# Pacing of the embedding-row gathers on the GpSimd queue, with a scratch tile in SBUF

A Trainium2 kernel in raw Bass, reviewed for correctness before it was run.

## The reference

~~~python
import numpy as np
import jax
import jax.numpy as jnp
def _softmax(x, axis=-1):
    return jax.nn.softmax(x, axis=axis)
def _gelu(x):
    return jax.nn.gelu(x, approximate=True)
def _silu(x):
    return jax.nn.silu(x)
def _sigmoid(x):
    return jax.nn.sigmoid(x)
def _layernorm(x, axis=-1, eps=1e-05):
    m = jnp.mean(x, axis=axis, keepdims=True)
    v = jnp.var(x, axis=axis, keepdims=True)
    return (x - m) / jnp.sqrt(v + eps)
def _scatter_add(tgt, idx, src, axis=0):
    return tgt.at[idx].add(src)
def _segment_sum(src, seg, n):
    return jax.ops.segment_sum(src, seg, n)
kernel_name = 'mk_dlrm_tower_d1_rec_r8_db6373'
def setup_inputs(seed: int=0):
    np.random.seed(seed)
    _w = jnp.asarray
    def _rec_inputs():
        import jax
        import jax.numpy as jnp
        _tk = jax.random.key(seed)
        dense_ctx = jax.random.normal(jax.random.fold_in(_tk, 190), (2048, 16), jnp.float32)
        ids = jnp.stack([jax.random.randint(jax.random.fold_in(_tk, 200 + f), (2048,), 0, v, jnp.int32) for f, v in enumerate([1000, 12500, 1250, 1250, 12500, 125000, 125000, 125000, 12500, 1250, 1000, 12500, 12500, 12500, 125000, 125000, 1250, 125000, 12500, 12500, 12500, 12500, 1250, 1250, 1000, 12500, 12500, 1250, 1250, 12500, 1000, 12500, 12500, 12500, 1000, 12500, 1250, 1250, 1000, 1000])], axis=1)
        tbl_0 = 0.05 * jax.random.normal(jax.random.fold_in(_tk, 500 + 0), (1000, 32), jnp.float32)
        tbl_1 = 0.05 * jax.random.normal(jax.random.fold_in(_tk, 500 + 1), (12500, 32), jnp.float32)
        tbl_2 = 0.05 * jax.random.normal(jax.random.fold_in(_tk, 500 + 2), (1250, 32), jnp.float32)
        tbl_3 = 0.05 * jax.random.normal(jax.random.fold_in(_tk, 500 + 3), (1250, 32), jnp.float32)
        tbl_4 = 0.05 * jax.random.normal(jax.random.fold_in(_tk, 500 + 4), (12500, 32), jnp.float32)
        tbl_5 = 0.05 * jax.random.normal(jax.random.fold_in(_tk, 500 + 5), (125000, 32), jnp.float32)
        tbl_6 = 0.05 * jax.random.normal(jax.random.fold_in(_tk, 500 + 6), (125000, 32), jnp.float32)
        tbl_7 = 0.05 * jax.random.normal(jax.random.fold_in(_tk, 500 + 7), (125000, 32), jnp.float32)
        tbl_8 = 0.05 * jax.random.normal(jax.random.fold_in(_tk, 500 + 8), (12500, 32), jnp.float32)
        tbl_9 = 0.05 * jax.random.normal(jax.random.fold_in(_tk, 500 + 9), (1250, 32), jnp.float32)
        tbl_10 = 0.05 * jax.random.normal(jax.random.fold_in(_tk, 500 + 10), (1000, 32), jnp.float32)
        tbl_11 = 0.05 * jax.random.normal(jax.random.fold_in(_tk, 500 + 11), (12500, 32), jnp.float32)
        tbl_12 = 0.05 * jax.random.normal(jax.random.fold_in(_tk, 500 + 12), (12500, 32), jnp.float32)
        tbl_13 = 0.05 * jax.random.normal(jax.random.fold_in(_tk, 500 + 13), (12500, 32), jnp.float32)
        tbl_14 = 0.05 * jax.random.normal(jax.random.fold_in(_tk, 500 + 14), (125000, 32), jnp.float32)
        tbl_15 = 0.05 * jax.random.normal(jax.random.fold_in(_tk, 500 + 15), (125000, 32), jnp.float32)
        tbl_16 = 0.05 * jax.random.normal(jax.random.fold_in(_tk, 500 + 16), (1250, 32), jnp.float32)
        tbl_17 = 0.05 * jax.random.normal(jax.random.fold_in(_tk, 500 + 17), (125000, 32), jnp.float32)
        tbl_18 = 0.05 * jax.random.normal(jax.random.fold_in(_tk, 500 + 18), (12500, 32), jnp.float32)
        tbl_19 = 0.05 * jax.random.normal(jax.random.fold_in(_tk, 500 + 19), (12500, 32), jnp.float32)
        tbl_20 = 0.05 * jax.random.normal(jax.random.fold_in(_tk, 500 + 20), (12500, 32), jnp.float32)
        tbl_21 = 0.05 * jax.random.normal(jax.random.fold_in(_tk, 500 + 21), (12500, 32), jnp.float32)
        tbl_22 = 0.05 * jax.random.normal(jax.random.fold_in(_tk, 500 + 22), (1250, 32), jnp.float32)
        tbl_23 = 0.05 * jax.random.normal(jax.random.fold_in(_tk, 500 + 23), (1250, 32), jnp.float32)
        tbl_24 = 0.05 * jax.random.normal(jax.random.fold_in(_tk, 500 + 24), (1000, 32), jnp.float32)
        tbl_25 = 0.05 * jax.random.normal(jax.random.fold_in(_tk, 500 + 25), (12500, 32), jnp.float32)
        tbl_26 = 0.05 * jax.random.normal(jax.random.fold_in(_tk, 500 + 26), (12500, 32), jnp.float32)
        tbl_27 = 0.05 * jax.random.normal(jax.random.fold_in(_tk, 500 + 27), (1250, 32), jnp.float32)
        tbl_28 = 0.05 * jax.random.normal(jax.random.fold_in(_tk, 500 + 28), (1250, 32), jnp.float32)
        tbl_29 = 0.05 * jax.random.normal(jax.random.fold_in(_tk, 500 + 29), (12500, 32), jnp.float32)
        tbl_30 = 0.05 * jax.random.normal(jax.random.fold_in(_tk, 500 + 30), (1000, 32), jnp.float32)
        tbl_31 = 0.05 * jax.random.normal(jax.random.fold_in(_tk, 500 + 31), (12500, 32), jnp.float32)
        tbl_32 = 0.05 * jax.random.normal(jax.random.fold_in(_tk, 500 + 32), (12500, 32), jnp.float32)
        tbl_33 = 0.05 * jax.random.normal(jax.random.fold_in(_tk, 500 + 33), (12500, 32), jnp.float32)
        tbl_34 = 0.05 * jax.random.normal(jax.random.fold_in(_tk, 500 + 34), (1000, 32), jnp.float32)
        tbl_35 = 0.05 * jax.random.normal(jax.random.fold_in(_tk, 500 + 35), (12500, 32), jnp.float32)
        tbl_36 = 0.05 * jax.random.normal(jax.random.fold_in(_tk, 500 + 36), (1250, 32), jnp.float32)
        tbl_37 = 0.05 * jax.random.normal(jax.random.fold_in(_tk, 500 + 37), (1250, 32), jnp.float32)
        tbl_38 = 0.05 * jax.random.normal(jax.random.fold_in(_tk, 500 + 38), (1000, 32), jnp.float32)
        tbl_39 = 0.05 * jax.random.normal(jax.random.fold_in(_tk, 500 + 39), (1000, 32), jnp.float32)
        _rk = jax.random.fold_in(_tk, 7)
        W_top1 = 0.0354441 * jax.random.normal(jax.random.fold_in(_tk, 801), (796, 512), jnp.float32)
        W_top2 = 0.0441942 * jax.random.normal(jax.random.fold_in(_tk, 802), (512, 256), jnp.float32)
        W_top3 = 0.0625 * jax.random.normal(jax.random.fold_in(_tk, 803), (256, 1), jnp.float32)
        b_top1 = jnp.zeros((512,), jnp.float32)
        b_top2 = jnp.zeros((256,), jnp.float32)
        return (dense_ctx, ids, tbl_0, tbl_1, tbl_2, tbl_3, tbl_4, tbl_5, tbl_6, tbl_7, tbl_8, tbl_9, tbl_10, tbl_11, tbl_12, tbl_13, tbl_14, tbl_15, tbl_16, tbl_17, tbl_18, tbl_19, tbl_20, tbl_21, tbl_22, tbl_23, tbl_24, tbl_25, tbl_26, tbl_27, tbl_28, tbl_29, tbl_30, tbl_31, tbl_32, tbl_33, tbl_34, tbl_35, tbl_36, tbl_37, tbl_38, tbl_39, W_top1, b_top1, W_top2, b_top2, W_top3)
    dense_ctx, ids, tbl_0, tbl_1, tbl_2, tbl_3, tbl_4, tbl_5, tbl_6, tbl_7, tbl_8, tbl_9, tbl_10, tbl_11, tbl_12, tbl_13, tbl_14, tbl_15, tbl_16, tbl_17, tbl_18, tbl_19, tbl_20, tbl_21, tbl_22, tbl_23, tbl_24, tbl_25, tbl_26, tbl_27, tbl_28, tbl_29, tbl_30, tbl_31, tbl_32, tbl_33, tbl_34, tbl_35, tbl_36, tbl_37, tbl_38, tbl_39, W_top1, b_top1, W_top2, b_top2, W_top3 = _rec_inputs()
    def _L0_rec_setup():
        import jax, jax.numpy as jnp
        import numpy as np
        NUM_FIELDS = 40
        EMBED_DIM = 32
        BATCH = 512
        NUM_PAIRS = NUM_FIELDS * (NUM_FIELDS - 1) // 2
        key = jax.random.key(seed)
        k1, k2 = jax.random.split(key)
        inputs = jax.random.normal(k1, (BATCH, NUM_FIELDS, EMBED_DIM), dtype=jnp.float32)
        std = (2.0 / (EMBED_DIM + EMBED_DIM)) ** 0.5
        bilinear_matrices = jax.random.normal(k2, (NUM_PAIRS, EMBED_DIM, EMBED_DIM), dtype=jnp.float32) * std
        return {'inputs': inputs, 'bilinear_matrices': bilinear_matrices}
    _L0_rec_all = _L0_rec_setup()
    _L0_rec_in = {k: v for k, v in _L0_rec_all.items() if k in ('bilinear_matrices',)}
    del _L0_rec_all
    return {'dense_ctx': dense_ctx, 'ids': ids, 'tbl_0': tbl_0, 'tbl_1': tbl_1, 'tbl_2': tbl_2, 'tbl_3': tbl_3, 'tbl_4': tbl_4, 'tbl_5': tbl_5, 'tbl_6': tbl_6, 'tbl_7': tbl_7, 'tbl_8': tbl_8, 'tbl_9': tbl_9, 'tbl_10': tbl_10, 'tbl_11': tbl_11, 'tbl_12': tbl_12, 'tbl_13': tbl_13, 'tbl_14': tbl_14, 'tbl_15': tbl_15, 'tbl_16': tbl_16, 'tbl_17': tbl_17, 'tbl_18': tbl_18, 'tbl_19': tbl_19, 'tbl_20': tbl_20, 'tbl_21': tbl_21, 'tbl_22': tbl_22, 'tbl_23': tbl_23, 'tbl_24': tbl_24, 'tbl_25': tbl_25, 'tbl_26': tbl_26, 'tbl_27': tbl_27, 'tbl_28': tbl_28, 'tbl_29': tbl_29, 'tbl_30': tbl_30, 'tbl_31': tbl_31, 'tbl_32': tbl_32, 'tbl_33': tbl_33, 'tbl_34': tbl_34, 'tbl_35': tbl_35, 'tbl_36': tbl_36, 'tbl_37': tbl_37, 'tbl_38': tbl_38, 'tbl_39': tbl_39, 'W_top1': W_top1, 'b_top1': b_top1, 'W_top2': W_top2, 'b_top2': b_top2, 'W_top3': W_top3, 'L0_rec_bilinear_matrices': _L0_rec_in['bilinear_matrices']}
def reference(dense_ctx, ids, tbl_0, tbl_1, tbl_2, tbl_3, tbl_4, tbl_5, tbl_6, tbl_7, tbl_8, tbl_9, tbl_10, tbl_11, tbl_12, tbl_13, tbl_14, tbl_15, tbl_16, tbl_17, tbl_18, tbl_19, tbl_20, tbl_21, tbl_22, tbl_23, tbl_24, tbl_25, tbl_26, tbl_27, tbl_28, tbl_29, tbl_30, tbl_31, tbl_32, tbl_33, tbl_34, tbl_35, tbl_36, tbl_37, tbl_38, tbl_39, W_top1, b_top1, W_top2, b_top2, W_top3, L0_rec_bilinear_matrices):
    import jax
    import jax.numpy as jnp
    def _L0_rec_ref(inputs, bilinear_matrices):
        import jax, jax.numpy as jnp
        import numpy as np
        NUM_FIELDS = 40
        EMBED_DIM = 32
        BATCH = 512
        NUM_PAIRS = NUM_FIELDS * (NUM_FIELDS - 1) // 2
        num_fields = inputs.shape[1]
        iidx, jidx = jnp.triu_indices(num_fields, k=1)
        xi = inputs[:, iidx, :]
        xj = inputs[:, jidx, :]
        out = jnp.einsum('bpd,pde,bpe->bp', xi, bilinear_matrices, xj)
        return out
    e = jnp.stack([tbl_0[ids[:, 0]], tbl_1[ids[:, 1]], tbl_2[ids[:, 2]], tbl_3[ids[:, 3]], tbl_4[ids[:, 4]], tbl_5[ids[:, 5]], tbl_6[ids[:, 6]], tbl_7[ids[:, 7]], tbl_8[ids[:, 8]], tbl_9[ids[:, 9]], tbl_10[ids[:, 10]], tbl_11[ids[:, 11]], tbl_12[ids[:, 12]], tbl_13[ids[:, 13]], tbl_14[ids[:, 14]], tbl_15[ids[:, 15]], tbl_16[ids[:, 16]], tbl_17[ids[:, 17]], tbl_18[ids[:, 18]], tbl_19[ids[:, 19]], tbl_20[ids[:, 20]], tbl_21[ids[:, 21]], tbl_22[ids[:, 22]], tbl_23[ids[:, 23]], tbl_24[ids[:, 24]], tbl_25[ids[:, 25]], tbl_26[ids[:, 26]], tbl_27[ids[:, 27]], tbl_28[ids[:, 28]], tbl_29[ids[:, 29]], tbl_30[ids[:, 30]], tbl_31[ids[:, 31]], tbl_32[ids[:, 32]], tbl_33[ids[:, 33]], tbl_34[ids[:, 34]], tbl_35[ids[:, 35]], tbl_36[ids[:, 36]], tbl_37[ids[:, 37]], tbl_38[ids[:, 38]], tbl_39[ids[:, 39]]], axis=1)
    z = _L0_rec_ref(e, L0_rec_bilinear_matrices)
    z = z.reshape(z.shape[0], -1)
    h = jnp.concatenate([z, dense_ctx], axis=1)
    h = jnp.maximum(h @ W_top1 + b_top1, 0.0)
    h = jnp.maximum(h @ W_top2 + b_top2, 0.0)
    y = h @ W_top3
    return y
_drawn_inputs = setup_inputs
def setup_inputs(seed=0):
    import zlib
    import numpy as np
    out = dict(_drawn_inputs(seed))
    spreads = {'b_top1': (0.0, 0.1), 'b_top2': (0.0, 0.1)}
    factors = {'tbl_0': 3.629,
     'tbl_1': 3.32,
     'tbl_2': 3.452,
     'tbl_3': 3.023,
     'tbl_4': 3.279,
     'tbl_5': 3.19,
     'tbl_6': 3.509,
     'tbl_7': 3.327,
     'tbl_8': 3.081,
     'tbl_9': 2.975,
     'tbl_10': 3.212,
     'tbl_11': 3.587,
     'tbl_12': 3.003,
     'tbl_13': 3.224,
     'tbl_14': 3.284,
     'tbl_15': 3.447,
     'tbl_16': 3.212,
     'tbl_17': 3.227,
     'tbl_18': 3.57,
     'tbl_19': 3.265,
     'tbl_20': 3.078,
     'tbl_21': 3.327,
     'tbl_22': 3.225,
     'tbl_23': 2.947,
     'tbl_24': 3.389,
     'tbl_25': 3.482,
     'tbl_26': 3.159,
     'tbl_27': 3.455,
     'tbl_28': 3.283,
     'tbl_29': 3.203,
     'tbl_30': 3.255,
     'tbl_31': 3.001,
     'tbl_32': 3.357,
     'tbl_33': 3.225,
     'tbl_34': 3.27,
     'tbl_35': 3.161,
     'tbl_36': 3.48,
     'tbl_37': 3.331,
     'tbl_38': 3.479,
     'tbl_39': 3.096}
    for name, (base, spread) in spreads.items():
        noise = np.random.default_rng([zlib.crc32(name.encode()), seed]).standard_normal(out[name].shape)
        drawn = base * np.exp(spread * noise) if base else spread * noise
        out[name] = jnp.asarray(drawn.astype(out[name].dtype))
    for name, factor in factors.items():
        out[name] = (out[name] * factor).astype(out[name].dtype)
    return out
~~~

## The kernel before

This version passed the check below.

Parts that the change does not touch are left out, as marked.

~~~python
import numpy as np
import concourse.bass as bass
import concourse.mybir as mybir
from contextlib import ExitStack
F32 = mybir.dt.float32
F16 = mybir.dt.float16
BF16 = mybir.dt.bfloat16
I32 = mybir.dt.int32
ALU = mybir.AluOpType
ACT = mybir.ActivationFunctionType
P = 128
FIELDS, DIM = 40, 32
BATCH, DENSE = 2048, 16
H1, H2 = 512, 256
CF = P // DIM
CHUNKS = FIELDS // CF
PAIRS = FIELDS * (FIELDS - 1) // 2
ROWS = [256, 512, 512, 512, 256]
OFF = [sum(ROWS[:o]) for o in range(len(ROWS))]
BLOCKS = len(ROWS)
NB = max(ROWS)
SUBS = NB // P
assert sum(ROWS) == BATCH
CHUNK_OF_STEP = [CHUNKS - 1 - c for c in range(CHUNKS)]
# ... lines 25 to 28 left out
UNITS = [u for a in CHUNK_OF_STEP for u in units_of(a)]
NU = len(UNITS)
FIRST_UNIT = {c: UNITS.index(units_of(a)[0]) for c, a in enumerate(CHUNK_OF_STEP) if units_of(a)}
UPT = 8
ZT = (NU + UPT - 1) // UPT
DENSE_SLOT = UPT - 1
# ... lines 35 to 44 left out
                js.remove(a)
                first += 1
            if js:
                runs.append((t, a, min(js), max(js), first))
    return runs
RUNS = slot_runs()
SLOT = {(a, J): slot + J - lo for _, a, lo, hi, slot in RUNS for J in range(lo, hi + 1)}
assert len(SLOT) == NU
CYCLES, FIRST_CYCLE = [], []
for _o in range(BLOCKS):
    _k = 0
    FIRST_CYCLE.append(len(CYCLES))
    while _k < NU:
        _ks = [_k]
        while (len(_ks) * ROWS[_o] < NB and _ks[-1] + 1 < NU and (_ks[-1] + 1) % UPT
               and UNITS[_ks[-1] + 1][0] == UNITS[_k][0]):
            _ks.append(_ks[-1] + 1)
        CYCLES.append((_o, _ks))
        _k += len(_ks)
G = len(CYCLES)
FIRST_CYCLE.append(G)
CYCLE_OF = {(o, k): g for g, (o, ks) in enumerate(CYCLES) for k in ks}
def pair(i, j):
    return i * (FIELDS - 1) - i * (i - 1) // 2 + (j - i - 1)
W_WIDTH = [P * len(units_of(a)) for a in CHUNK_OF_STEP]
W_START = [sum(W_WIDTH[:c]) for c in range(CHUNKS)]
W_COLS = sum(W_WIDTH)
def w_col(a, J):
    return W_START[CHUNK_OF_STEP.index(a)] + P * (J - a - (a % 2))
def back_pairs(a):
    return [(CF - 1 - f, CF - 1 - g, pair(CF * (a + 1) + f, CF * (a + 1) + g))
            for f in range(CF) for g in range(f + 1, CF)]
W_LOADS = [0 if a == CHUNKS - 1 else CF + (len(back_pairs(a)) if a % 2 == 0 else 0) for a in CHUNK_OF_STEP]
W1_LOADS = []
for _t, _a, _lo, _hi, _slot in RUNS:
    for _i in range(CF * _a, CF * _a + CF):
        _j = max(CF * _lo, _i + 1)
        if _j < CF * _hi + CF:
            W1_LOADS.append((_t, DIM * (_i - CF * _a) + CF * _slot + _j - CF * _lo, pair(_i, _j), CF * _hi + CF - _j))
    if _lo == _a:
        for _r, _q, _p in back_pairs(_a):
            W1_LOADS.append((_t, DIM * _r + CF * _slot + _q, _p, 1))
for _r in range(CF):
    W1_LOADS.append((ZT - 1, DIM * _r + CF * DENSE_SLOT, PAIRS + CF * _r, CF))
MLP_LOADS = len(W1_LOADS) + 4
KC, KP = 10, 125
GROUPS = [[36, 37, 38, 39], [0, 2, 3], [24, 9, 22, 23], [28, 30, 27]]
LOOKED = [f for fs in GROUPS for f in fs]
VOCAB = {36: 1250, 37: 1250, 38: 1000, 39: 1000, 0: 1000, 2: 1250, 3: 1250, 24: 1000, 9: 1250, 22: 1250, 23: 1250,
         28: 1250, 30: 1000, 27: 1250}
FIRST_LOOK = [0, 0, 1, 1]
SPLIT_ORDER = [0, 1, 3, 2]
SPLIT_AT = {1: 1, 3: 4, 2: 7}
def looks_of(o, J):
    return [q for q, fs in enumerate(GROUPS) if o >= FIRST_LOOK[q] and any(f // CF == J for f in fs)]
def gathered_fields(o, a):
    return [f for f in range(CF) if not any(CF * a + f in GROUPS[q] for q in looks_of(o, a))]
GATHERED = {(o, c): gathered_fields(o, a) for o in range(BLOCKS) for c, a in enumerate(CHUNK_OF_STEP)}
def pieces(fields):
    found = []
    for f in fields:
        J, q = f // CF, f % CF
        if found and found[-1][0] == J and found[-1][2] == q and found[-1][1] != 1:
            found[-1] = (J, found[-1][1], q + 1)
        else:
            found.append((J, q, q + 1))
    return found
RINGED = CHUNK_OF_STEP[1:-1]
MLP_DEPTH = [ZT] * (H1 // P) + [H1 // P] * (H2 // P) + [H2 // P]
RESULTS = len(MLP_DEPTH)
JOBS = [("look", 0, 0)]
MISC_AT = {g: [] for g in range(-1, G)}
def depth(job):
    return KC if job[0] == "look" else MLP_DEPTH[job[2]]
def place(jobs, first, last):
    weight = {job: 3 * NB if job[0] == "look" else 4 * ROWS[job[1]] for job in jobs}
    total = sum(weight[job] * depth(job) for job in jobs)
    done, at = 0, first - 1
    for job in jobs:
        JOBS.append(job)
        at += 1
        for i in range(depth(job)):
            at = max(at, first + done * (last - first) // total)
            MISC_AT[at].append(job + (i,))
            done += weight[job]
    assert at < last
def mlp_jobs(o, js=range(RESULTS)):
    return [("mlp", o, j) for j in js]
for _job, _first, _last in ((("look", 1, 0), 0, 4), (("look", 0, 1), 4, 8), (("look", 1, 3), 8, 13),
                            (("look", 1, 2), 13, FIRST_CYCLE[1])):
    place([_job], _first, _last)
for _o in range(1, BLOCKS):
    _mlp, _next = mlp_jobs(_o - 1), _o + 1 < BLOCKS
    place(_mlp[:2] + [("look", _o, 1)] + _mlp[2:4] + [("look", _o + 1, 0)] * _next + _mlp[4:]
          + [("look", _o + 1, 3), ("look", _o + 1, 2)] * _next, FIRST_CYCLE[_o], FIRST_CYCLE[_o + 1] - 1)
for _j in range(RESULTS):
    JOBS.append(("mlp", BLOCKS - 1, _j))
JOB = {job: n for n, job in enumerate(JOBS)}
JOB_PARTS = {job: depth(job) for job in JOBS}
LOOK_ORDER = [job[1:] for job in JOBS if job[0] == "look"]
LOOK_PART = {(o, q, k): n * KC + k for n, (o, q) in enumerate(LOOK_ORDER) for k in range(KC)}
assert all(LOOK_ORDER.index((o, q)) >= 0 for q in range(len(GROUPS)) for o in range(FIRST_LOOK[q], BLOCKS))
SPLIT = {q: n for n, q in enumerate(SPLIT_ORDER)}
TURN_AT = {g: [] for g in range(-2, G)}
for _o in range(BLOCKS):
    for _c in range(CHUNKS):
        if GATHERED[(_o, _c)]:
            TURN_AT[max(-2, CYCLE_OF[(_o, FIRST_UNIT[_c])] - (3 if _o else 2))].append((_o, _c))
TURNS = [t for g in range(-2, G) for t in TURN_AT[g]]
TURN = {t: n for n, t in enumerate(TURNS)}
FIRST_TURN = [min(n for n, t in enumerate(TURNS) if t[0] == o) for o in range(BLOCKS)]
TWINS = [(o, a) for o in range(BLOCKS) for a in CHUNK_OF_STEP if a % 2 == 0]
TWIN_CYCLE = [CYCLE_OF[(o, UNITS.index((a, a)))] for o, a in TWINS]
TWIN_AT = {g: [] for g in range(-2, G)}
MIX_AT = {g: [] for g in range(-2, G)}
def turn_cycle(o, J):
    return next((g for g in TURN_AT if (o, CHUNK_OF_STEP.index(J)) in TURN_AT[g]), -2)
for _n, (_o, _a) in enumerate(TWINS):
    _mix = max(turn_cycle(_o, _a), TWIN_CYCLE[_n] - 3)
    MIX_AT[_mix].append(_n)
    TWIN_AT[min(_mix, max(turn_cycle(_o, _a + 1), TWIN_CYCLE[_n - 1] + 1 if _n else -2))].append(_n)
LEAD = 0.8
GATHER_ORDER = [[(c, f) for oo, c in TURNS if oo == o for f in GATHERED[(o, c)]] for o in range(BLOCKS)]
def due(o, c, f):
    at = o + GATHER_ORDER[o].index((c, f)) / len(GATHER_ORDER[o]) - LEAD
    b = int(at)
    return int(FIRST_CYCLE[b] + (at - b) * (FIRST_CYCLE[b + 1] - FIRST_CYCLE[b])) if at > 0 else 0
DUE = {(o, c, f): due(o, c, f) for o in range(BLOCKS) for c, f in GATHER_ORDER[o]}
assert all(at + 6 <= g or at == 0 for (o, c, f), at in DUE.items() for g in TURN_AT if (o, c) in TURN_AT[g])
BURST = 4
U_SLOTS = 3
U_USERS = []
for _g in range(-2, G):
    if 0 <= _g + 1 < G:
        U_USERS += [("half", _g + 1, 0), ("half", _g + 1, 1)]
    U_USERS += [("turn",) + t for t in TURN_AT[_g]]
U_USE = {user: n for n, user in enumerate(U_USERS)}
X_SLOTS, R_SLOTS, P_SLOTS, Z_SLOTS, ONES = 12, 7, 6, 10, 4
assert all(sum(m[0] == "look" for m in ms) < ONES for ms in MISC_AT.values())
def x_slot(o, J):
    return (o * len(RINGED) + RINGED.index(J)) % X_SLOTS
def turned_with(slot, n):
    return sum((ROWS[o] // P) * len(GATHERED[(o, c)]) for o, c in TURNS[:n + 1] if TURN[(o, c)] % R_SLOTS == slot)
def dlrm_tower(nc, dense_ctx, ids, tables, W_top1, b_top1, W_top2, b_top2, W_top3, bil, out):
    with ExitStack() as ctx:
        def sb(name, shape, dt=F32):
            return ctx.enter_context(nc.sbuf_tensor(name, shape, dt))
        def ps(name, shape):
            return ctx.enter_context(nc.psum_tensor(name, shape, F32))
        def sem(name):
            return ctx.enter_context(nc.semaphore(name))
        NL = len(LOOKED)
        idx = sb("idx", [P, BATCH // P, FIELDS], I32)
        idx_h = sb("idx_h", [P, BATCH // P, NL], F16)
        ident_h = sb("ident_h", [P, P], F16)
        idx_wide = [sb(f"idx_wide{n}", [KP, CF, NB], F16) for n in range(2)]
        row_of = sb("row_of", [P, KC])
        row_of_i = sb("row_of_i", [P, KC], I32)
        tabs = sb("tabs", [P, NL, 3, KC * DIM], BF16)
        ones = sb("ones", [KP, ONES, CF, NB], BF16)
        rows = sb("rows", [P, R_SLOTS, SUBS, CF, DIM])
        x_T = sb("x_T", [P, X_SLOTS, NB])
        x_look = sb("x_look", [P, 3, NB])
        x_twin = sb("x_twin", [P, 2, NB])
        W = sb("W", [P, W_COLS])
        prod = sb("prod", [P, P_SLOTS, 2, NB])
        z = sb("z", [P, Z_SLOTS, NB])
        W1 = sb("W1", [P, ZT, H1])
        W2 = sb("W2", [P, H1 // P, H2])
        W3 = sb("W3", [P, H2 // P])
        b1 = sb("b1", [P, H1 // P])
        b2 = sb("b2", [P, H2 // P])
        h1 = sb("h1", [P, H1 // P, NB])
        h2 = sb("h2", [P, H2 // P, NB])
        y = sb("y", [1, NB])
        prods = prod[:].rearrange("p s r n -> p (s r n)")
        spare_z = z[:, ZT:, :].rearrange("p s n -> p (s n)")
        spare_h, spare_h1, spare_W = (t[:].rearrange("p m n -> p (m n)") for t in (h2, h1, W2))
        TABS = [len(fs) * KC * DIM for fs in GROUPS]
        stage = [prods[:, 0:TABS[0]], spare_z[:, 0:TABS[1]], spare_h1[:, 0:TABS[2]], spare_W[:, 0:TABS[3]]]
        rest = [prods[:, TABS[0]:2 * TABS[0]], spare_h[:, 0:TABS[1]], spare_z[:, 0:TABS[2]], spare_h[:, 0:TABS[3]]]
        stage, rest = ([t.rearrange("p (f n) -> p f n", n=KC * DIM) for t in ts] for ts in (stage, rest))
        idx_T = h1[:].rearrange("p m n -> p (m n)")[0:NL, :].bitcast(F16)[:, 0:BATCH]
        dense = sb("dense", [P, SUBS, CF, DIM])
        ident = sb("ident", [P, P])
        select = sb("select", [P, 2 * DIM - CF])
        idx_rows = nc.dram_tensor("idx_rows", (NL, BATCH), F16).ap()
        U = ps("U", [P, 2 * U_SLOTS, NB])
        bank_z = ps("bank_z", [P, NB])
        misc = ps("misc", [P, NB])
        ids_loaded, ids_rest_loaded = sem("ids_loaded"), sem("ids_rest_loaded")
        W_zeroed, stage_zeroed, W1_zeroed = sem("W_zeroed"), sem("stage_zeroed"), sem("W1_zeroed")
        late_stage_zeroed = sem("late_stage_zeroed")
        select_zeroed, constants, rows_zeroed = sem("select_zeroed"), sem("constants"), sem("rows_zeroed")
        ident_made, row_of_made = sem("ident_made"), sem("row_of_made")
        tabs_landed = [sem(f"tabs_landed{q}") for q in range(len(GROUPS))]
        hi_split, rest_made, mid_split, mid_rest_made, low_split = (
            sem("hi_split"), sem("rest_made"), sem("mid_split"), sem("mid_rest_made"), sem("low_split"))
        idx_h_made, idx_h_rest_made, idx_T_full, idx_T_made = sem("idx_h_made"), sem("idx_h_rest_made"), sem("idx_T_full"), sem("idx_T_made")
        ident_h_made, wide_full, wide_made = sem("ident_h_made"), sem("wide_full"), sem("wide_made")
        idx_stored = sem("idx_stored")
        wide_landed = [sem(f"wide_landed{n}") for n in range(2)]
        row_of_f_made = sem("row_of_f_made")
        ones_made, ones_used = sem("ones_made"), sem("ones_used")
        gathered = [sem(f"gathered{s}") for s in range(R_SLOTS)]
        turned, turn_kept = sem("turned"), sem("turn_kept")
        twin_copied = sem("twin_copied")
        W_landed = [sem(f"W_landed{c}") for c in range(CHUNKS)]
        mlp_loaded = sem("mlp_loaded")
        U_made, multiplied, summed = sem("U_made"), sem("multiplied"), sem("summed")
        z_kept, z_read = sem("z_kept"), sem("z_read")
        mlp_full, misc_kept = sem("mlp_full"), sem("misc_kept")
        y_stored = sem("y_stored")
        dense_loaded = sem("dense_loaded")
        block = ctx.enter_context(nc.Block())
        def load_tab(queue, q, f):
            queue.dma_start(stage[q][0:VOCAB[f] // KC, GROUPS[q].index(f), :],
                            tables[f].rearrange("(p k) d -> p (k d)", k=KC)).then_inc(tabs_landed[q], 16)
        def group_cols(q):
            at = LOOKED.index(GROUPS[q][0])
            return slice(at, at + len(GROUPS[q]))
        def tab_cols(h):
            return slice(h * KC // 2 * DIM, (h + 1) * KC // 2 * DIM)
        def last_use(n):
            o, i = divmod(n, len(RINGED))
            return 2 * (CYCLE_OF[(o, UNITS.index((0, RINGED[i])))] + 1)
        def x_of(o, J):
            if J in RINGED:
                return x_T[:, x_slot(o, J), 0:ROWS[o]]
            return x_look[:, o % 2 if J else 2, 0:ROWS[o]]
        def free_of(o, J):
            if J in RINGED:
                n = o * len(RINGED) + RINGED.index(J) - X_SLOTS
                return last_use(n) if n >= 0 else 0
            if J == 0:
                return 2 * FIRST_CYCLE[o]
            return 2 * (CYCLE_OF[(o - 2, UNITS.index((0, J)))] + 1) if o > 1 else 0
        @block.sync
        def _(sp):
            tiles = ids.rearrange("(t p) f -> p t f", p=P)
            sp.dma_start(idx[:, 0:ROWS[0] // P, :], tiles[:, 0:ROWS[0] // P, :]).then_inc(ids_loaded, 16)
            def load_W(c):
                a = CHUNK_OF_STEP[c]
                for r in range(CF):
                    i = CF * a + r
                    first = i + 1 if a % 2 == 0 else CF * a + CF
                    at = w_col(a, a) + (r + 1) * DIM if a % 2 == 0 else w_col(a, a + 1)
                    if first < FIELDS:
                        sp.dma_start(W[r * DIM:(r + 1) * DIM, at:W_START[c] + W_WIDTH[c]
                                       ].rearrange("d (j e) -> d j e", e=DIM),
                                     bil[pair(i, first):pair(i, FIELDS - 1) + 1].rearrange("j d e -> d j e")
                                     ).then_inc(W_landed[c], 16)
                for r, q, p in back_pairs(a) if a % 2 == 0 else []:
                    at = w_col(a, a) + q * DIM
                    sp.dma_start(W[r * DIM:(r + 1) * DIM, at:at + DIM], bil[p]).then_inc(W_landed[c], 16)
            def load_wide(o, q):
                n = LOOK_ORDER.index((o, q))
                if n > 1:
                    sp.wait_ge(ones_made, (n - 1) * KC)
                sp.dma_start(idx_wide[n % 2][:, 0:len(GROUPS[q]), 0:ROWS[o]],
                             idx_rows[group_cols(q), OFF[o]:OFF[o] + ROWS[o]].partition_broadcast(KP)
                             ).then_inc(wide_landed[n % 2], 16)
            def load_dense(o):
                if o:
                    sp.wait_ge(summed, FIRST_CYCLE[o])
                for t in range(ROWS[o] // P):
                    sp.dma_start(dense[:, t, :, CF * DENSE_SLOT:],
                                 dense_ctx[OFF[o] + t * P:OFF[o] + t * P + P, :].rearrange("p (r s) -> p r s", s=CF)
                                 ).then_inc(dense_loaded, 16)
            def store_y(o):
                sp.wait_ge(misc_kept, JOB[("mlp", o, RESULTS - 1)] + 1)
                sp.dma_start(out[OFF[o]:OFF[o] + ROWS[o], :].rearrange("n o -> o n"), y[0:1, 0:ROWS[o]]
                             ).then_inc(y_stored, 16)
            load_tab(sp, 0, 36)
            load_tab(sp, 0, 37)
            sp.wait_ge(stage_zeroed, 1)
            load_tab(sp, 0, 38)
            load_tab(sp, 0, 39)
            sp.dma_start(idx[:, ROWS[0] // P:, :], tiles[:, ROWS[0] // P:, :]).then_inc(ids_rest_loaded, 16)
            sp.wait_ge(W_zeroed, 1)
            load_W(1)
            for f in GROUPS[1]:
                load_tab(sp, 1, f)
            load_W(2)
            sp.wait_ge(idx_stored, 16)
            load_wide(1, 0)
            load_wide(0, 1)
            load_W(3)
            load_W(4)
            sp.wait_ge(late_stage_zeroed, 1)
            for q in (3, 2):
                for f in GROUPS[q]:
                    load_tab(sp, q, f)
            sp.wait_ge(W1_zeroed, 1)
            load_dense(0)
            for c in range(5, CHUNKS):
                load_W(c)
            load_wide(1, 3)
            for t, row, at, m in W1_LOADS[:len(W1_LOADS) // 2]:
                sp.dma_start(W1[row:row + m, t, :], W_top1[at:at + m, :]).then_inc(mlp_loaded, 16)
            load_wide(1, 2)
            for t, row, at, m in W1_LOADS[len(W1_LOADS) // 2:]:
                sp.dma_start(W1[row:row + m, t, :], W_top1[at:at + m, :]).then_inc(mlp_loaded, 16)
            sp.wait_ge(rest_made, 2 * SPLIT[3] + 2)
            sp.dma_start(W2[:], W_top2.rearrange("(m p) n -> p m n", p=P)).then_inc(mlp_loaded, 16)
            with nc.allow_non_contiguous_dma(reason="biases and output column, a few values"):
                sp.dma_start(W3[:], W_top3.rearrange("(m p) o -> p (m o)", p=P)).then_inc(mlp_loaded, 16)
                sp.dma_start(b1[:], b_top1.rearrange("(m p) -> p m", p=P)).then_inc(mlp_loaded, 16)
                sp.dma_start(b2[:], b_top2.rearrange("(m p) -> p m", p=P)).then_inc(mlp_loaded, 16)
            for o in range(1, BLOCKS):
                load_wide(o, 1)
                load_dense(o)
                if o + 1 < BLOCKS:
                    for q in (0, 3, 2):
                        load_wide(o + 1, q)
                store_y(o - 1)
            store_y(BLOCKS - 1)
            sp.wait_ge(y_stored, 16 * BLOCKS)
        @block.gpsimd
        def _(pool):
            nc.gpsimd.memset(ident[:], 0.0).then_inc(ident_made, 1)
            nc.gpsimd.iota(row_of_i[:], pattern=[[1, KC]], base=0, channel_multiplier=KC).then_inc(row_of_made, 1)
            pool.wait_ge(ident_made, 1)
            nc.gpsimd.affine_select(out=ident[:], in_=ident[:], compare_op=ALU.not_equal, fill=1.0, base=0,
                                    pattern=[[-1, P]], channel_multiplier=1).then_inc(ident_made, 1)
            pool.wait_ge(ids_loaded, 16)
            begun = [0] * R_SLOTS
            for n, (o, c) in enumerate(TURNS):
                if n == 1:
                    pool.wait_ge(misc_kept, JOB[("look", 0, 0)] + 1)
                if n >= R_SLOTS:
                    pool.wait_ge(turned, n - R_SLOTS + 1)
                for f in GATHERED[(o, c)]:
                    field = CF * CHUNK_OF_STEP[c] + f
                    if DUE[(o, c, f)]:
                        pool.wait_ge(summed, DUE[(o, c, f)])
                    if n == FIRST_TURN[1] and f == GATHERED[(o, c)][0]:
                        pool.wait_ge(ids_rest_loaded, 16)
                        pool.wait_ge(rows_zeroed, 1)
                    for t in range(ROWS[o] // P):
                        nc.gpsimd.indirect_dma_start(
                            out=rows[:, n % R_SLOTS, t, f, :], out_offset=None, in_=tables[field][:, :],
                            in_offset=bass.IndirectOffsetOnAxis(
                                ap=idx[:, OFF[o] // P + t, field:field + 1], axis=0),
                        ).then_inc(gathered[n % R_SLOTS], 16)
                        begun[n % R_SLOTS] += 1
                        if sum(begun) % BURST == 0 and n > 0:
                            pool.wait_ge(gathered[n % R_SLOTS], 16 * begun[n % R_SLOTS])
        @block.scalar
        def _(act):
            def split_hi(q):
                fs = group_cols(q)
                act.wait_ge(tabs_landed[q], 16 * len(GROUPS[q]))
                for h in range(2):
                    nc.scalar.activation(tabs[0:KP, fs, 0, tab_cols(h)], stage[q][0:KP, :, tab_cols(h)], ACT.Copy
                                         ).then_inc(hi_split, 1)
            def split_mid(q):
                fs = group_cols(q)
                for h in range(2):
                    act.wait_ge(rest_made, 2 * SPLIT[q] + h + 1)
                    nc.scalar.activation(tabs[0:KP, fs, 1, tab_cols(h)], rest[q][0:KP, :, tab_cols(h)], ACT.Copy
                                         ).then_inc(mid_split, 1)
            def keep_z(o, t):
                act.wait_ge(summed, CYCLE_OF[(o, min(NU, t * UPT + UPT) - 1)] + 1)
                at = o * ZT + t
                if at >= Z_SLOTS:
                    earlier, part = divmod(at - Z_SLOTS, ZT)
                    if part < ZT - 1:
                        act.wait_ge(z_read, earlier * (ZT - 1) + part + 1)
                    else:
                        act.wait_ge(mlp_full, earlier * RESULTS + H1 // P)
                nc.scalar.activation(z[:, at % Z_SLOTS, 0:ROWS[o]], bank_z[:, 0:ROWS[o]], ACT.Copy
                                     ).then_inc(z_kept, 1)
            def keep_turn(o, c):
                n, N = TURN[(o, c)], ROWS[o]
                at = 2 * (U_USE[("turn", o, c)] % U_SLOTS)
                J = CHUNK_OF_STEP[c]
                if free_of(o, J):
                    act.wait_ge(multiplied, free_of(o, J))
                act.wait_ge(turned, n + 1)
                for _, lo, hi in pieces([CF * J + f for f in GATHERED[(o, c)]]):
                    last = nc.scalar.activation(x_of(o, J)[lo * DIM:hi * DIM, :], U[lo * DIM:hi * DIM, at, 0:N],
                                                ACT.Copy)
                last.then_inc(turn_kept, 1)
            def keep_look(o, q):
                act.wait_ge(ones_used, LOOK_PART[(o, q, KC - 1)] + 1)
                for J, lo, hi in pieces(GROUPS[q]):
                    if free_of(o, J):
                        act.wait_ge(multiplied, free_of(o, J))
                    last = nc.scalar.activation(x_of(o, J)[lo * DIM:hi * DIM, :], misc[lo * DIM:hi * DIM, 0:ROWS[o]],
                                                ACT.Copy)
                last.then_inc(misc_kept, 1)
            def wait_kept(o, J):
                c = CHUNK_OF_STEP.index(J)
                if GATHERED[(o, c)]:
                    act.wait_ge(turn_kept, TURN[(o, c)] + 1)
                for q in looks_of(o, J):
                    act.wait_ge(misc_kept, JOB[("look", o, q)] + 1)
            def copy_twin(n):
                (o, a), N = TWINS[n], ROWS[TWINS[n][0]]
                if n:
                    act.wait_ge(multiplied, 2 * (TWIN_CYCLE[n - 1] + 1))
                wait_kept(o, a + 1)
                for r in range(CF):
                    nc.scalar.activation(x_twin[r * DIM:(r + 1) * DIM, 1, 0:N],
                                         x_of(o, a + 1)[(CF - 1 - r) * DIM:(CF - r) * DIM, :], ACT.Copy)
                for r in range(2):
                    nc.scalar.activation(x_twin[r * DIM:(r + 1) * DIM, 0, 0:N],
                                         x_of(o, a + 1)[(CF - 1 - r) * DIM:(CF - r) * DIM, :], ACT.Copy)
            def mix_twin(n):
                (o, a), N = TWINS[n], ROWS[TWINS[n][0]]
                wait_kept(o, a)
                nc.scalar.activation(x_twin[2 * DIM:, 0, 0:N], x_of(o, a)[2 * DIM:, :], ACT.Copy
                                     ).then_inc(twin_copied, 1)
            def keep_mlp(o, j, bank):
                N = ROWS[o]
                act.wait_ge(mlp_full, o * RESULTS + j + 1)
                if j < H1 // P:
                    done = nc.scalar.activation(h1[:, j, 0:N], bank[:, 0:N], ACT.Relu, bias=b1[:, j:j + 1])
                elif j < RESULTS - 1:
                    m = j - H1 // P
                    done = nc.scalar.activation(h2[:, m, 0:N], bank[:, 0:N], ACT.Relu, bias=b2[:, m:m + 1])
                else:
                    if o:
                        act.wait_ge(y_stored, o * 16)
                    done = nc.scalar.activation(y[0:1, 0:N], bank[0:1, 0:N], ACT.Copy)
                done.then_inc(misc_kept, 1)
            act.wait_ge(wide_full, 1)
            nc.scalar.activation(idx_wide[0][:, :, 0:ROWS[0]].rearrange("p (b s) n -> p b s n", s=2),
                                 U[0:KP, 4:6, :].rearrange("p b (s n) -> p b s n", s=2), ACT.Copy
                                 ).then_inc(wide_made, 1)
            nc.scalar.activation(dense[:].rearrange("p t r d -> p t (r d)"),
                                 ident[:].unsqueeze(1).to_broadcast([P, SUBS, P]), ACT.Copy, scale=0.0)
            nc.scalar.activation(W1[:].rearrange("p t n -> p (t n)").rearrange("p (b n) -> p b n", n=P),
                                 ident[:].unsqueeze(1).to_broadcast([P, ZT * H1 // P, P]), ACT.Copy, scale=0.0
                                 ).then_inc(W1_zeroed, 1)
            split_hi(0)
            split_mid(0)
            act.wait_ge(idx_T_full, 1)
            nc.scalar.activation(idx_T, U[0:NL, 0:BATCH // NB, :].rearrange("p b n -> p (b n)"), ACT.Copy
                                 ).then_inc(idx_T_made, 1)
            act.wait_ge(idx_T_made, 1)
            act.dma_start(idx_rows[:, :], idx_T).then_inc(idx_stored, 16)
            keep_look(0, 0)
            for g in range(-2, G + 1):
                for q, at in SPLIT_AT.items():
                    if g == at - 1:
                        split_hi(q)
                    if g == at + 1:
                        split_mid(q)
                if g >= 1:
                    o, ks = CYCLES[g - 1]
                    if ks[-1] % UPT == UPT - 1 or ks[-1] == NU - 1:
                        keep_z(o, ks[-1] // UPT)
                if g == G:
                    break
                for kind, o, j, i in MISC_AT.get(g, []):
                    if i == JOB_PARTS[(kind, o, j)] - 1:
                        if kind == "look":
                            keep_look(o, j)
                        else:
                            keep_mlp(o, j, misc)
                if g == -2:
                    copy_twin(0)
                for o, c in TURN_AT[g]:
                    keep_turn(o, c)
                for n in TWIN_AT[g]:
                    if n:
                        copy_twin(n)
                for n in MIX_AT[g]:
                    mix_twin(n)
            for j in range(RESULTS):
                keep_mlp(BLOCKS - 1, j, misc if j == 0 else U[:, j - 1, :])
        @block.vector
        def _(dve):
            nc.vector.memset(stage[0][3 * DIM:, 2:4, :], 0.0)
            nc.vector.memset(stage[1][3 * DIM:, 0:1, :], 0.0).then_inc(stage_zeroed, 1)
            dve.wait_ge(ident_made, 2)
            nc.vector.tensor_copy(ident_h[:], ident[:]).then_inc(ident_h_made, 1)
            dve.wait_ge(row_of_made, 1)
            nc.vector.tensor_copy(row_of[:], row_of_i[:]).then_inc(row_of_f_made, 1)
            beside = [(LOOKED.index(f), f, n) for f, n in ((36, 4), (0, 1), (2, 2), (24, 1), (9, 1), (22, 2), (28, 1),
                                                           (30, 1), (27, 1))]
            def to_half(t0, t1, runs):
                for at, f, n in runs:
                    last = nc.vector.tensor_copy(idx_h[:, t0:t1, at:at + n], idx[:, t0:t1, f:f + n])
                return last
            dve.wait_ge(ids_loaded, 16)
            to_half(0, ROWS[0] // P, beside[:1]).then_inc(idx_h_made, 1)
            for a in range(0, CHUNKS, 2):
                zero = nc.vector.memset(W[:, w_col(a, a):w_col(a, a) + P], 0.0)
            zero.then_inc(W_zeroed, 1)
            nc.vector.memset(stage[2][3 * DIM:, 0:1, :], 0.0)
            nc.vector.memset(stage[3][3 * DIM:, 1:2, :], 0.0).then_inc(late_stage_zeroed, 1)
            def split_rest(q):
                fs = group_cols(q)
                for h in range(2):
                    dve.wait_ge(hi_split, 2 * SPLIT[q] + h + 1)
                    nc.vector.tensor_tensor(rest[q][0:KP, :, tab_cols(h)], stage[q][0:KP, :, tab_cols(h)],
                                            tabs[0:KP, fs, 0, tab_cols(h)], ALU.subtract).then_inc(rest_made, 1)
            def split_low(q):
                fs = group_cols(q)
                for h in range(2):
                    dve.wait_ge(mid_split, 2 * SPLIT[q] + h + 1)
                    nc.vector.tensor_tensor(tabs[0:KP, fs, 2, tab_cols(h)], rest[q][0:KP, :, tab_cols(h)],
                                            tabs[0:KP, fs, 1, tab_cols(h)], ALU.subtract).then_inc(low_split, 1)
            def one_hot(o, q, k):
                N, fs = ROWS[o], GROUPS[q]
                n, job = LOOK_PART[(o, q, k)], LOOK_ORDER.index((o, q))
                if k == 0:
                    if job == 0:
                        dve.wait_ge(wide_made, 1)
                    else:
                        dve.wait_ge(wide_landed[job % 2], 16 * ((job + 1) // 2))
                if n >= ONES:
                    dve.wait_ge(ones_used, n - ONES + 1)
                nc.vector.tensor_scalar(ones[:, n % ONES, 0:len(fs), 0:N], idx_wide[job % 2][:, 0:len(fs), 0:N],
                                        row_of[0:KP, k:k + 1], None, ALU.is_equal).then_inc(ones_made, 1)
            def multiply(g, h):
                o, ks = CYCLES[g]
                N = ROWS[o]
                at = 2 * (U_USE[("half", g, h)] % U_SLOTS)
                to = prod[:, (2 * g + h) % P_SLOTS]
# ... lines 568 to 631 left out
        def _(pe):
# ... lines 633 to 658 left out
            def turn(o, c):
                n = TURN[(o, c)]
                at = wait_U(("turn", o, c))
                pe.wait_ge(gathered[n % R_SLOTS], 16 * turned_with(n % R_SLOTS, n))
                for t in range(ROWS[o] // P):
                    last = nc.tensor.transpose(U[:, at, t * P:(t + 1) * P],
                                               rows[:, n % R_SLOTS, t].rearrange("p f d -> p (f d)"), ident[:])
                last.then_inc(turned, 1)
            def project(g):
# ... lines 668 to 788 left out
def kernel(**inputs):
# ... lines 790 to 793 left out
    for name, value in inputs.items():
        a = np.ascontiguousarray(value)
        arrays["in_" + name] = a
        args[name] = nc.dram_tensor("in_" + name, a.shape, mybir.dt.from_np(a.dtype), kind="ExternalInput").ap()
    out = nc.dram_tensor("out_y", (BATCH, 1), F32, kind="ExternalOutput").ap()
# ... lines 799 to 803 left out
~~~

## The change

The GpSimd queue issues about 430 indirect row gathers, and past the first turn it used to stop after every fourth one until all gathers issued so far in the current turn had landed. The new version keeps a gap after every burst but fills it with a memset of a scratch tile, so the queue no longer pays the full DMA completion latency. Gathers can then run further ahead, while slot reuse stays governed by `turned` and data readiness by the PE wait on `gathered`.

~~~diff
--- before.py
+++ after.py
@@ -216,8 +216,9 @@
         b2 = sb("b2", [P, H2 // P])
         h1 = sb("h1", [P, H1 // P, NB])
         h2 = sb("h2", [P, H2 // P, NB])
         y = sb("y", [1, NB])
+        pause = sb("pause", [P, NB])
         prods = prod[:].rearrange("p s r n -> p (s r n)")
         spare_z = z[:, ZT:, :].rearrange("p s n -> p (s n)")
         spare_h, spare_h1, spare_W = (t[:].rearrange("p m n -> p (m n)") for t in (h2, h1, W2))
         TABS = [len(fs) * KC * DIM for fs in GROUPS]
@@ -388,9 +389,9 @@
                                 ap=idx[:, OFF[o] // P + t, field:field + 1], axis=0),
                         ).then_inc(gathered[n % R_SLOTS], 16)
                         begun[n % R_SLOTS] += 1
                         if sum(begun) % BURST == 0 and n > 0:
-                            pool.wait_ge(gathered[n % R_SLOTS], 16 * begun[n % R_SLOTS])
+                            nc.gpsimd.memset(pause[:], 0.0)
         @block.scalar
         def _(act):
             def split_hi(q):
                 fs = group_cols(q)
~~~

## The check

The check is the build for the chip, then a run in the instruction-level simulator with its race detector on. The run must end, and the outputs must be finite and agree with the reference within bounds. The ways it can end:

A. it passes
B. a data race: two accesses to the same memory (SBUF, PSUM or DRAM) that nothing orders, a PSUM bank conflict among them
C. a semaphore race: a wait that different increments can meet, or an increment or clear that is not ordered with a wait and can change what the wait sees
D. deadlock or hang: instructions wait on each other for ever, whether the build finds the cycle, the simulator stops, or the run times out
E. NaN or inf turns up in an output or on the way
F. wrong values: finite, but they differ from the reference by more than the check allows
G. a read of memory that was never written or still holds another tile's data, or an access out of bounds
H. the build refuses the kernel: no space, an operand or instruction that the hardware rules do not allow, or a check of the builder such as low-precision accumulation
I. the chip stops the program with an error

## The review, before the run

**What the removed wait ordered.** The deleted line was `pool.wait_ge(gathered[n % R_SLOTS], 16 * begun[n % R_SLOTS])`. If it guarded anything besides pace, that guard is now gone, so each use of `rows` and `gathered` needs checking.

- **Gather to transpose (read after write).** PE still runs `pe.wait_ge(gathered[n % R_SLOTS], 16 * turned_with(n % R_SLOTS, n))` before reading the slot. `turned_with` sums `(ROWS[o] // P) * len(GATHERED[(o, c)])` over all turns of that slot up to n. That matches the Pool loop, one gather per field and 128-row tile, 16 per gather. Safe.
- **Slot reuse.** `pool.wait_ge(turned, n - R_SLOTS + 1)` holds turn n until turn n-7 has been transposed, and that transpose had waited for all its gathers. Both the write-after-read and the DMA-after-DMA write on a slot are ordered without the deleted line.
- **Semaphore ambiguity.** One `gathered` semaphore has only one turn's gathers in flight, by the `turned` wait. The DMA page of the Trainium skill warns that partial completions of several DMAs can meet an intermediate value. The remaining wait asks for the full total, which no subset reaches. Removing the intermediate wait only removes waiters.
- **Zeroed rows and late ids.** `ids_rest_loaded` and `rows_zeroed` are still waited for at `FIRST_TURN[1]`. Block 0 uses only tiles 0 and 1 of each slot (`ROWS[0] // P` is 2). Its one partly gathered chunk, J=0, is turn 8 and falls in slot 1 after a full four-field turn, so no unwritten bytes appear there.

**Deadlock.** Pool now waits on strictly less. `summed` through `DUE`, `turned` and `misc_kept` are unchanged, and PE never waits for a burst. No new cycle arises.

**Outstanding gathers.** Previously about seven were in flight. Now seven slots bound them: 7 × 2 × 4 = 56 in block 0. In later blocks the 26 gathered fields per tile give at most about 90, and `DUE` spreads those. At roughly nine descriptors per engine and side this is some 800, a large number but far from 65,535, which in any case is an HWDGE limit. The GpSimd ring in the 16 KiB carveout is the relevant limit, and it is not clearly exceeded.

**SBUF space.** The largest tensors per partition are `tabs` 26880, `W` 25600 (50 units × 128 × 4), `x_T` and `prod` 24576 each, `z` 20480, `ones` 16384, and `rows` and `W1` 14336 each. Everything together comes to about 210208 bytes. With `pause` (512 × 4 = 2048) it is about 212256. The SBUF page of the Trainium skill gives 224 KiB less 16 KiB of descriptor scratch, about 208 KiB. A few hundred bytes remain, also with 32-byte padding of the small tensors. It fits, narrowly.

**The scratch tile.** `pause` is written about 105 times by GpSimd and never read. No other engine or DMA touches it, so there is no cross-engine race and no uninitialised read. Memset on fp32 SBUF is legal on GpSimd.

The open point is that successive `nc.gpsimd.memset(pause[:], 0.0)` overwrite the same bytes with no semaphore between them. Each Q7 core owns fixed partitions and takes instructions in order, so write after write to the same partition stays in order. The GpSimd page of the Trainium skill warns only about reading partitions that a different core wrote.

The kernel already relies on in-order completion within an engine: `W1_zeroed`, on the later activation, also covers the zeroing of `dense`. The wait between the `ident` memset and `affine_select` covers a read after write, which is a different hazard. A strict detector that orders one engine's writes only through semaphores would still report this pair. It deserves the least trust.

**Numerics.** Operands and arithmetic are unchanged. The shared SBUF port with VectorE affects time only.

Chances: A 0.59, B 0.25, C 0.02, D 0.03, E 0.01, F 0.01, G 0.01, H 0.06, I 0.02.

Forecast: A

## The result

The version failed with a data race.

~~~text
RaceCondition: Single-core race (core 0)
WRITE(pause) without proper synchronization with prior op WRITE(pause) which is Pool instruction #21, but this WRITE is only synchronized with Pool instructions through #8.
Prior Instruction I-347 :  PL Memset out=[dt.float32@pause_set:[[512, 128], [1, 512]]] mode=Const constant=0 
Current Instruction I-360 :  PL Memset out=[dt.float32@pause_set:[[512, 128], [1, 512]]] mode=Const constant=0 
~~~

## The repair

A later version passed the same check. Against the failing version:

~~~diff
--- before.py
+++ after.py
@@ -227,18 +227,19 @@
         stage, rest = ([t.rearrange("p (f n) -> p f n", n=KC * DIM) for t in ts] for ts in (stage, rest))
         idx_T = h1[:].rearrange("p m n -> p (m n)")[0:NL, :].bitcast(F16)[:, 0:BATCH]
         dense = sb("dense", [P, SUBS, CF, DIM])
         ident = sb("ident", [P, P])
         select = sb("select", [P, 2 * DIM - CF])
         idx_rows = nc.dram_tensor("idx_rows", (NL, BATCH), F16).ap()
         U = ps("U", [P, 2 * U_SLOTS, NB])
         bank_z = ps("bank_z", [P, NB])
         misc = ps("misc", [P, NB])
+        paused = sem("paused")
         ids_loaded, ids_rest_loaded = sem("ids_loaded"), sem("ids_rest_loaded")
         W_zeroed, stage_zeroed, W1_zeroed = sem("W_zeroed"), sem("stage_zeroed"), sem("W1_zeroed")
         late_stage_zeroed = sem("late_stage_zeroed")
         select_zeroed, constants, rows_zeroed = sem("select_zeroed"), sem("constants"), sem("rows_zeroed")
         ident_made, row_of_made = sem("ident_made"), sem("row_of_made")
         tabs_landed = [sem(f"tabs_landed{q}") for q in range(len(GROUPS))]
         hi_split, rest_made, mid_split, mid_rest_made, low_split = (
             sem("hi_split"), sem("rest_made"), sem("mid_split"), sem("mid_rest_made"), sem("low_split"))
         idx_h_made, idx_h_rest_made, idx_T_full, idx_T_made = sem("idx_h_made"), sem("idx_h_rest_made"), sem("idx_T_full"), sem("idx_T_made")
@@ -363,19 +364,19 @@
             sp.wait_ge(y_stored, 16 * BLOCKS)
         @block.gpsimd
         def _(pool):
             nc.gpsimd.memset(ident[:], 0.0).then_inc(ident_made, 1)
             nc.gpsimd.iota(row_of_i[:], pattern=[[1, KC]], base=0, channel_multiplier=KC).then_inc(row_of_made, 1)
             pool.wait_ge(ident_made, 1)
             nc.gpsimd.affine_select(out=ident[:], in_=ident[:], compare_op=ALU.not_equal, fill=1.0, base=0,
                                     pattern=[[-1, P]], channel_multiplier=1).then_inc(ident_made, 1)
             pool.wait_ge(ids_loaded, 16)
-            begun = [0] * R_SLOTS
+            begun, pauses = [0] * R_SLOTS, 0
             for n, (o, c) in enumerate(TURNS):
                 if n == 1:
                     pool.wait_ge(misc_kept, JOB[("look", 0, 0)] + 1)
                 if n >= R_SLOTS:
                     pool.wait_ge(turned, n - R_SLOTS + 1)
                 for f in GATHERED[(o, c)]:
                     field = CF * CHUNK_OF_STEP[c] + f
                     if DUE[(o, c, f)]:
                         pool.wait_ge(summed, DUE[(o, c, f)])
@@ -384,19 +385,21 @@
                         pool.wait_ge(rows_zeroed, 1)
                     for t in range(ROWS[o] // P):
                         nc.gpsimd.indirect_dma_start(
                             out=rows[:, n % R_SLOTS, t, f, :], out_offset=None, in_=tables[field][:, :],
                             in_offset=bass.IndirectOffsetOnAxis(
                                 ap=idx[:, OFF[o] // P + t, field:field + 1], axis=0),
                         ).then_inc(gathered[n % R_SLOTS], 16)
                         begun[n % R_SLOTS] += 1
                         if sum(begun) % BURST == 0 and n > 0:
-                            nc.gpsimd.memset(pause[:], 0.0)
+                            pauses += 1
+                            nc.gpsimd.memset(pause[:], 0.0).then_inc(paused, 1)
+                            pool.wait_ge(paused, pauses)
         @block.scalar
         def _(act):
             def split_hi(q):
                 fs = group_cols(q)
                 act.wait_ge(tabs_landed[q], 16 * len(GROUPS[q]))
                 for h in range(2):
                     nc.scalar.activation(tabs[0:KP, fs, 0, tab_cols(h)], stage[q][0:KP, :, tab_cols(h)], ACT.Copy
                                          ).then_inc(hi_split, 1)
             def split_mid(q):
~~~

## Which parts matter

Each of these was run through the same check:

- only the part of the repair at lines 236 to 236 (from `ids_loaded, ids_rest_loaded = sem("ids_loaded"), sem("ids_rest_loaded"`) of the failing version: failed with a data race, as before
- only the part of the repair at lines 372 to 372 (from `begun = [0] * R_SLOTS`) of the failing version: failed with a data race, as before
- the repair without its part at lines 393 to 393 (from `nc.gpsimd.memset(pause[:], 0.0)`) of the failing version: failed with a data race, as before

## Why

The fault is the line `nc.gpsimd.memset(pause[:], 0.0)`. It runs again and again on one tile, carries no `then_inc`, and nothing waits for it. Each execution overwrites the whole of `pause`, and no semaphore can show that the previous execution has finished.

The count of trips shows how little lies between two of them. Chunk 9 has no gathered fields, because fields 36 to 39 are all looked up from block 0 on. Turn 0 is therefore `(0, 1)`, fields 32 to 35. `ROWS[0] // P` is 2, so it issues 8 gathers, and `n > 0` excludes it from pausing.

Turn 1 is `(0, 2)`, with four gathered fields in block 0 and another 8 gathers. `sum(begun) % BURST == 0` holds at 12 and at 16, so the first two memsets both fall in turn 1. Between them stand four `indirect_dma_start` calls. `DUE` is 0 for those fields, because 7 / 33 - 0.8 is negative, so no wait stands between them either.

The message reports two Memsets with the same access pattern `[[512, 128], [1, 512]]`. The earlier is Pool instruction #21, and the later is "only synchronized with Pool instructions through #8". Pool does learn that some of its early work has finished. It waits for `ident_made` itself, and `misc_kept` comes back from engines that depended on Pool's start. Which instruction #8 is, and which trip was reported, the message does not say. The first two memsets are the natural candidates.

Later trips have no memset's increment to go by either. The only increments Pool issues after its set-up are those of the gathers on `gathered`. These report DMA landings, and no increment is attached to a memset. By the code there are 430 gathers, and 105 memsets that all write the same bytes.

The repair's part at line 393 removes the fault. `.then_inc(paused, 1)` makes each memset report its completion, and `pool.wait_ge(paused, pauses)` holds Pool until that memset is done. `paused` has one producer and `pauses` is its exact running total, so only the intended memset can meet each wait. This is a real ordering of the two writes, not a way of hiding them.

The other two parts, the semaphore and `pauses = 0`, are declarations which that part needs. Each alone still failed with a data race, and the repair without the part at line 393 failed too. Line 393 alone was not run and would lack both names. An increment without the wait was not run either.

The deleted wait on `gathered` is not the cause. The repaired version does not restore it and passes. Slot reuse rests on `turned`, and data readiness rests on PE's wait for `turned_with`.

Whether the shorter gap still paces the gathers as the old wait did, or gains any time, no run above shows.

## On a chip

Harm on a chip is unlikely: both writes put 0.0 into the same bytes, and no line shown reads `pause`, so any order leaves the same result. That rests on the code, and on the Trainium skill's GPSIMD Engine Reference, where each Q7 core serves its own 16 partitions of every instruction and takes the next instruction when its share is done. No chip run is shown.

## The review in hindsight

The review found the right pair, said that a detector ordering one engine's writes only through semaphores "would still report this pair", and named it as the place of least trust. It then gave B 0.25 and forecast A.

The step that went wrong is resting the forecast on "Each Q7 core owns fixed partitions and takes instructions in order, so write after write to the same partition stays in order." That is an argument about the hardware. The check includes a race detector, and nothing established that the detector accepts issue order on one engine.

The supporting precedent does not fit. `W1_zeroed` covering `dense` shows that a later instruction's completion vouches for an earlier one on the same engine. Here no later Pool compute instruction reports completion at all, and the `W1`/`dense` writes do not overlap each other.

The passing code pointed the other way. The review set aside `pool.wait_ge(ident_made, 1)` as "a read after write, which is a different hazard". But the `affine_select` has `out=ident[:]`, so the pair is also a write after write on the same Pool queue. On ScalarE, `wait_kept` likewise makes the engine wait on `turn_kept` and `misc_kept`, its own increments. This kernel spends semaphores on same-engine overlaps, and the new memset had none.

Its treatment of `gathered`, `turned`, space and deadlock held up: the repaired version keeps all of those, adds a wait of Pool on its own memsets, and passes.

## What to carry to other kernels

When a change adds an instruction in a loop that writes a fixed scratch tile, count the tile as a buffer reused on every trip, even if nobody reads it. Under manual synchronization, ask which increment proves that the previous write is done and which wait consumes it; in the runs above, program order on one queue did not count. Here the version with an increment on the write and a wait for its running total passed the same check. An argument that the chip keeps the order does not answer for a race detector.
